# Two-layer vision transformer over image patches with mixture-of-experts routing

A Trainium2 kernel in raw Bass, and a series of changes to it. Each change is traced through the code, then its result is given.

The kernel embeds 592 tokens, held as five row tiles of at most 128 rows, and runs two attention layers, each followed by later stages that include expert routing. TensorE's `rows` writes products to PSUM banks 0 to 3 (for `r_mid` to bank 6 as well) and later transposes the normalised tiles into banks 4 and 5. VectorE's `rows` adds the residual and takes the moments, GpSimd's `roots` raises the variances to the power -0.5, and VectorE then normalises. ScalarE evacuates many of the transposes and evaluates the activation functions. Each engine has its own instruction stream, and only semaphore counts such as `made`, `added`, `var`, `rstd`, `normed`, `turned` and `xt` order one engine against another.

## The inputs

The reference program's inputs, by name, type and shape:

~~~text
x: float32 [16, 3, 96, 96]
L0_tok_W: float32 [256, 768]
L0_tok_b: float32 [256]
L0_tok_cls_token: float32 [1, 1, 256]
L0_tok_pos_embed: float32 [1, 37, 256]
L0_attn_w_kv_down: float32 [256, 128]
L0_attn_w_kv_up: float32 [128, 2048]
L0_attn_w_q: float32 [256, 1024]
L0_attn_w_out: float32 [1024, 256]
L0_ffn_gate_w: float32 [8, 256]
L0_ffn_w_gate: float32 [8, 1024, 256]
L0_ffn_w_up: float32 [8, 1024, 256]
L0_ffn_w_down: float32 [8, 256, 1024]
L1_attn_ln1_g: float32 [256]
L1_attn_ln1_b: float32 [256]
L1_attn_Wq: float32 [256, 1024]
L1_attn_Wk: float32 [256, 1024]
L1_attn_Wv: float32 [256, 1024]
L1_attn_Wo: float32 [1024, 256]
L1_attn_ln2_g: float32 [256]
L1_attn_ln2_b: float32 [256]
L1_attn_Wf1: float32 [256, 1024]
L1_attn_Wf2: float32 [1024, 256]
L1_ffn_norm_scale: float32 [256]
L1_ffn_w_router: float32 [8, 256]
L1_ffn_w_up: float32 [8, 1024, 256]
L1_ffn_w_down: float32 [8, 256, 512]
~~~

## The kernel

This version passes the check below. Parts that the changes do not touch are left out, as marked.

~~~python
from contextlib import ExitStack
import concourse.bass as bass
from concourse import mybir
ALU = mybir.AluOpType
ACT = mybir.ActivationFunctionType
AXX = mybir.AxisListType.X
F32 = mybir.dt.float32
F32R = mybir.dt.float32r
BF16 = mybir.dt.bfloat16
U32 = mybir.dt.uint32
P = 128
IMAGES, D, SEQ = 16, 256, 37
TOK = IMAGES * SEQ
KD = D // P
NG, TG = IMAGES // 2, 2 * SEQ
GROUPS = [(TG * g, TG) for g in range(NG)]
TILES = [(t, min(P, TOK - t)) for t in range(0, TOK, P)]
NT = len(TILES)
EARLY = 2 * P
MEETS = [(t0 // TG, (t0 + size - 1) // TG) for t0, size in TILES]
PARTS = [sum(b - a + 1 for a, b in MEETS[:i]) for i in range(NT + 1)]
HALF = TOK // 2
PD = 768
KP = PD // P
HEADS, DH = 16, 64
HD = HEADS * DH
KH = HD // P
RANK = 128
HU = 8
UNITS = NG * HEADS // HU
LAG = 3
NPM = LAG + 1
EXPERTS = 8
GE = NG * EXPERTS
PICKS = SEQ // EXPERTS * 2
# ... lines 36 to 39 left out
DF = 1024
KF = DF // P
BLOCKS = (2 * TOK + EXPERTS * (P - 1)) // P
LEVELS = -(-TOK // P)
EPS_LN, EPS_RMS, EPS_DEN = 1e-5, 1e-6, 1e-6
SCALE = DH ** -0.5
MASKED = -1e30
W0 = 2 * KD * I0 + K0 * D
W1 = KD * 2 * I1 + K1 * D
BANK = 512
CONST = {}
# ... lines 51 to 55 left out
    CONST[_name] = (_at, _at + _width)
    _at += _width
NCONST = _at
GAIN1, BIAS1, GAIN2, BIAS2, NSCALE = range(5)
VALUE_PIECES = [sum(PARTS[f + 1] - PARTS[f] for f in range(i % 2, i + 1, 2)) for i in range(NT)]
def tiles_of(g):
    return [i for i in range(NT) if MEETS[i][0] <= g <= MEETS[i][1]]
def batches(tiles):
    return [range(i, min(i + 2, len(tiles))) for i in range(0, len(tiles), 2)]
FFN_BATCHES = [range(0, 2)] + [range(i, i + 1) for i in range(2, NT)]
def column_pieces(t0, n):
    out = []
    if t0 < BANK:
        w = min(n, BANK - t0)
        out.append((lambda m: m, lambda m: t0, 0, w))
    if t0 + n > BANK:
        a = max(t0, BANK)
        out.append((lambda m: 2, lambda m: a - BANK + m * (TOK - BANK), a - t0, t0 + n - a))
    return out
def vit_tower(nc, patches_a, patches_b, tok_w, places, add_a, add_b, w_q, w_kvd, w_kvu, w_out, gate_w, w_e0,
              l1_wq, l1_wk, l1_wv, l1_wo, l1_wf1, l1_wf2, params, router, w_e1, consts, out):
    with ExitStack() as ctx:
        base = (nc.sbuf_base + 31) // 32 * 32
        end = nc.sbuf_usable_end
        def put(name, shape, offset, dt=F32):
            size = 4
            for n in shape[1:]:
                size *= n
            return nc.alloc_sbuf_tensor_at(name, shape, dt, offset=offset), offset + (size + 31) // 32 * 32
        def sem(name):
            return ctx.enter_context(nc.semaphore(name))
# ... lines 87 to 125 left out
        B = at
# ... lines 127 to 167 left out
        C = at
# ... lines 169 to 183 left out
        E = at
# ... lines 185 to 224 left out
        ps = ctx.enter_context(nc.psum_tensor("ps", [P, 8, BANK], F32))
        def const(name, rows=P):
            a, z_ = CONST[name]
            return cst[0:rows, a:z_]
# ... lines 229 to 237 left out
        class Rows:
            def __init__(self, name, two=False):
                self.made, self.added = sem(name + "_made"), sem(name + "_added")
                self.var, self.rstd = sem(name + "_var"), sem(name + "_rstd")
# ... lines 242 to 284 left out
        xs = nc.dram_tensor("xs", ((BLOCKS + 2) * P, D), F32, kind="Internal").ap()
        block = ctx.enter_context(nc.Block())
        @block.sync
        def _(sp):
# ... lines 289 to 315 left out
            sp.dma_start(wout[:], w_out).then_inc(d_par, 16)
            sp.dma_start(gw[:], gate_w).then_inc(d_par, 16)
            sp.dma_start(rw[:], router).then_inc(d_par, 16)
            sp.dma_start(par[:], params).then_inc(d_par, 16)
            sp.wait_ge(zeros_set, 1)
            sp.dma_start(xs.rearrange("(n p) d -> p n d", p=P), zeros[:]).then_inc(d_zeroed, 16)
            sp.wait_ge(r_tok.made, NT)
            sp.dma_start(slot0[1][:], w_e0[1]).then_inc(d_e0[1], 16)
            sp.wait_ge(d_zeroed, 16)
            place_values(a0)
            sp.dma_start(slot0[0][:], w_e0[0]).then_inc(d_e0[0], 16)
            sp.wait_ge(r_out0.made, NT)
            sp.dma_start(slot0[2][:], w_e0[2]).then_inc(d_e0[2], 16)
            for e in range(3, EXPERTS):
# ... lines 330 to 337 left out
            for n in range(2):
                sp.dma_start(slot1[n][:], w_e1[n]).then_inc(d_e1[n], 16)
            sp.wait_ge(r_ffn.made, NT)
            for n in range(2, 4):
                sp.dma_start(slot1[n][:], w_e1[n]).then_inc(d_e1[n], 16)
# ... lines 343 to 354 left out
        MID_BANKS = [0, 1, 2, 3, 6]
        GATHER_BANKS = [[7, 6], [4, 5]]
# ... lines 357 to 362 left out
        def chunks(w):
            width = w.shape[2]
            return [(k, slice(c, min(c + BANK, width))) for k in range(w.shape[1]) for c in range(0, width, BANK)]
# ... lines 366 to 371 left out
        WF_CHUNKS = sum(len(chunks(w)) for w, _, _ in parts_f)
# ... lines 373 to 400 left out
        def _(pe):
            def rows(r, tiles, product, src, step_lag=4, first=0, scores=None, ring=range(4)):
                n = len(tiles)
                for s in range(n + step_lag):
                    if first <= s < n:
                        if s >= len(ring):
                            pe.wait_ge(r.added, s - len(ring) + 1)
                        product(s, ps[0:tiles[s][1], ring[s % len(ring)], 0:D]).then_inc(r.made, 1)
                    if s >= step_lag:
                        i = s - step_lag
                        pe.wait_ge(r.normed, i + 1)
                        if i >= 2:
                            pe.wait_ge(r.xt, i - 1)
                        turn(src[0:tiles[i][1], i, :], tiles[i][1], 4 + i % 2).then_inc(r.turned, 1)
                        if scores is not None and i >= 1:
                            pe.wait_ge(r.xt, i)
                            scores(i - 1)
                if scores is not None:
                    pe.wait_ge(r.xt, n)
                    scores(n - 1)
            def router_scores(xt, weights, spans, made):
                def scores(i):
                    for n, (t0, size) in enumerate(spans):
                        if sum(TILES[i]) - TILES[i][1] < t0 + size <= sum(TILES[i]):
                            for k in range(KD):
                                last = nc.tensor.matmul(ps[0:size, 6, n * EXPERTS:(n + 1) * EXPERTS],
                                                        xt[:, k, t0:t0 + size], weights[:, k, :],
                                                        start=(k == 0), stop=(k == KD - 1))
                            last.then_inc(made, 1)
                return scores
# ... lines 431 to 435 left out
            def projections(a, jobs, deps):
                for j, (operands, _) in enumerate(jobs):
                    if j in deps:
                        for s, n in deps[j]:
                            pe.wait_ge(s, n)
                    if j >= 8:
                        pe.wait_ge((a.by_act, a.by_dve)[j % 2], (j - 8) // 2 + 1)
                    n = len(operands)
                    for k, (lhs, rhs) in enumerate(operands):
                        last = nc.tensor.matmul(job_bank(j, lhs, rhs), lhs, rhs, start=(k == 0), stop=(k == n - 1))
                    last.then_inc(a.made, 1)
            def job_bank(j, lhs, rhs):
                return ps[0:lhs.shape[1], j % 8, 0:rhs.shape[1]]
            def attention(a, values, out_rows, tiles, product):
                for s in range(UNITS + LAG + 1):
                    if s < 2 * NT:
                        if s >= 1:
                            pe.wait_ge(a.v, s)
                        operands = values(s // 2, s % 2)
                        for k, (lhs, rhs) in enumerate(operands):
                            last = nc.tensor.matmul(ps[0:TILES[s // 2][1], 7, :], lhs, rhs, start=(k == 0),
                                                    stop=(k == len(operands) - 1))
                        last.then_inc(a.v_made, 1)
                    if s < UNITS:
                        if s >= 2:
                            pe.wait_ge(a.masked, s - 1)
                        gs, hs = s * HU // HEADS, s * HU % HEADS
                        for n in range(HU):
                            m, r = (hs + n) // 2, (hs + n) % 2 * DH
                            cols = slice(gs * TG, (gs + 1) * TG)
                            last = nc.tensor.matmul(
                                ps[0:TG, 2 * (s % 2) + n % 2, n // 2 * TG:(n // 2 + 1) * TG],
                                qt[r:r + DH, m, cols], kt[r:r + DH, m, cols], start=True, stop=True)
                        last.then_inc(a.scored, 1)
                    u = s - LAG - 1
                    g, h0 = u * HU // HEADS, u * HU % HEADS
                    if u >= 0:
                        pe.wait_ge(a.pt, u + 1)
                        for i in tiles_of(g):
                            pe.wait_ge(a.d_v[i % 2], 16 * VALUE_PIECES[i])
                        if u >= 1:
                            pe.wait_ge(a.y, u)
                        for n in range(HU):
                            r = n % 2 * DH
                            last = nc.tensor.matmul(
                                ps[r:r + DH, 6, n // 2 * TG:(n // 2 + 1) * TG],
                                v[0:TG, g, (h0 + n) * DH:(h0 + n + 1) * DH],
                                pt[0:TG, u % 2, place(n) * TG:(place(n) + 1) * TG], start=True, stop=True)
                        last.then_inc(a.y_made, 1)
                    u = s - LAG
                    if 0 <= u < UNITS:
                        pe.wait_ge(a.p, u + 1)
                        if u >= 1:
                            pe.wait_ge(a.pt, u)
                        for n in range(HU):
                            last = nc.tensor.transpose(
                                ps[0:TG, 4 + n // 4, (n % 4) * TG:(n % 4 + 1) * TG],
                                pm[0:TG, u % NPM, n * TG:(n + 1) * TG], ident[0:TG, 0:TG])
                        last.then_inc(a.pt_made, 1)
                    i = s - UNITS
                    if i >= 0:
                        pe.wait_ge(a.masked, UNITS - 1 + i // 2 if i < 2 else UNITS)
                        pe.wait_ge(a.y, units_before(sum(tiles[i])))
                        product(i, ps[0:tiles[i][1], i, 0:D]).then_inc(out_rows.made, 1)
            def units_before(token):
                return -(-token // TG) * (HEADS // HU)
            def product_of(lhs, rhs, blocks, tiles):
                def product(s, dst):
                    t0, size = tiles[s]
                    for k in range(blocks):
                        last = nc.tensor.matmul(dst, lhs[:, k, t0:t0 + size], rhs[:, k, :],
                                                start=(k == 0), stop=(k == blocks - 1))
                    return last
                return product
            pe.wait_ge(d_tok, 32)
            def patch_rows(i, dst):
                t0, size = TILES[i]
                if t0 == EARLY:
                    pe.wait_ge(d_pat[1], 16)
                if i == NT - 1:
                    pe.wait_ge(d_const, 16)
                src, t = (pat_a, t0) if t0 < EARLY else (pat_b, t0 - EARLY)
                for k in range(KP):
                    if i == 0 and k == KP // 2:
                        pe.wait_ge(d_pat[0], 32)
                    nc.tensor.matmul(dst, src[:, k, t:t + size], wtok[:, k, :], start=(k == 0), stop=False)
                if i == 0:
                    pe.wait_ge(addp_set, 1)
                return nc.tensor.matmul(dst, place_of[:, t0:t0 + size], addp[:, 0, :], start=False, stop=True)
            rows(r_tok, TILES, patch_rows, x)
            projections(a0, jobs0, {0: [(w0_split, len(chunks(wkvd)) + len(chunks(wq0))), (r_tok.xt, 3)],
                                    1: [(r_tok.xt, NT)],
                                    2 + KH: [(a0.by_act, 1), (a0.by_dve, 1), (w0_split_up, len(chunks(wkvu)))]})
            pe.wait_ge(a0.by_act, (len(jobs0) + 1) // 2)
            pe.wait_ge(a0.by_dve, len(jobs0) // 2)
            pe.wait_ge(d_par, 64)
            product = product_of(qt, wout, KH, TILES)
            attention(a0, values0, r_out0, TILES, product)
            pe.wait_ge(a0.y, UNITS)
            rows(r_out0, TILES, product, x, first=LAG + 1, scores=router_scores(xt_a, gw, GROUPS, logits0))
            fresh = [True] * 3
            def residual(tiles):
                for i in tiles:
                    t0, size = TILES[i]
                    for m in range(KD):
                        for bank, col, off, w in column_pieces(t0, size):
                            bk = bank(m)
                            nc.tensor.matmul(ps[:, bk, col(m):col(m) + w], h[0:size, i, m * P:(m + 1) * P],
                                             ident[0:size, off:off + w], start=fresh[bk], stop=False,
                                             skip_group_check=True)
                            fresh[bk] = False
            residual(range(0, 2))
# ... lines 548 to 627 left out
            def h2_rows(s, dst):
# ... lines 629 to 633 left out
                return last
            rows(r_mid, TILES, h2_rows, nrm, ring=MID_BANKS)
            projections(a1, jobs1, {0: [(w_split, 2 * KD), (x_split, 3), (h2_set, NT)],
                                    4: [(r_mid.xt, NT)],
                                    KH: [(w_split, 4 * KD)],
                                    len(jobs1) // 2: [(x_split, NT)]})
            pe.wait_ge(w_split, 6 * KD)
            pe.wait_ge(a1.by_act, (len(jobs1) + 1) // 2)
            pe.wait_ge(a1.by_dve, len(jobs1) // 2)
            product = product_of(qt, wo1, KH, TILES)
            attention(a1, values1, r_out1, TILES, product)
            pe.wait_ge(a1.y, UNITS)
            rows(r_out1, TILES, product, nrm, first=LAG + 1)
            pe.wait_ge(r_out1.xt, NT)
            pe.wait_ge(wf_split, WF_CHUNKS)
            for j in range(2 * KF):
                c, m = j // KF, j % KF
                if j % KF == 0:
                    pe.wait_ge(x_split, NT + (NT if c else 3))
                if j >= 8:
                    pe.wait_ge(ffn_act, j - 7)
                operands = in_parts((wf1_hi, wf1_lo), (xb_hi, xb_lo), KD, slice(m * P, (m + 1) * P), half(c))
                for k, (lhs, rhs) in enumerate(operands):
                    last = nc.tensor.matmul(ps[:, j % 8, 0:HALF], lhs, rhs, start=(k == 0),
                                            stop=(k == len(operands) - 1))
                last.then_inc(ffn_made, 1)
            def ffn_rows(i, dst):
                t0, size = TILES[i]
                pe.wait_ge(ffn_act, 2 * KF if i == NT - 1 else KF + 1 + i)
# ... lines 663 to 675 left out
            nc.tensor.matmul(ps[:, 4, 0:NT * EXPERTS], before_bf[:], chosen[:], start=False, stop=True,
                             skip_group_check=True).then_inc(ranked, 1)
            def turn_block(landed):
                pe.wait_ge(d_xblk, landed)
# ... lines 680 to 707 left out
        def _(act):
            def turned(r, dst, gain=None, bias=None, tiles=range(NT)):
                for i in tiles:
                    t0, size = TILES[i]
# ... lines 712 to 715 left out
                    for k in range(KD if gain is not None else 0):
# ... lines 717 to 719 left out
                        else:
                            last = nc.scalar.activation(dst[:, k, t0:t0 + size], src[:, k, :], ACT.Identity,
                                                        scale=par[:, k, gain:gain + 1],
                                                        bias=par[:, k, bias:bias + 1])
                    last.then_inc(r.xt, 1)
            def attention(a, softmax):
                for s in range(UNITS + LAG + 1):
                    if s < 2 * NT:
                        i, n = s // 2, s % 2
                        act.wait_ge(a.v_made, s + 1)
                        if i >= 2 and n == 0:
                            act.wait_ge(a.d_v[i % 2], 16 * VALUE_PIECES[i - 2])
                        nc.scalar.activation(v_rows[0:TILES[i][1], i % 2, n * BANK:(n + 1) * BANK],
                                             ps[0:TILES[i][1], 7, :], ACT.Copy).then_inc(a.v, 1)
                    if s < UNITS:
                        if not softmax and s % 2 == 1:
                            if s == 1:
                                act.wait_ge(d_ffn, 32)
                            (w, hi, _), k, cols = wf_chunks[s // 2]
                            nc.scalar.activation(hi[:, k, cols], w[:, k, cols], ACT.Copy).then_inc(w_high, 1)
                    u = s - LAG - 1
                    if u >= 0:
                        g, m0 = u * HU // HEADS, u * HU % HEADS // 2
                        act.wait_ge(a.y_made, u + 1)
                        nc.scalar.activation(
                            qt[:, m0:m0 + HU // 2, g * TG:(g + 1) * TG],
                            ps[:, 6, 0:4 * TG].rearrange("p (m n) -> p m n", m=4), ACT.Copy).then_inc(a.y, 1)
                    if softmax and 1 <= s <= UNITS:
                        w = s - 1
                        act.wait_ge(a.shifted, w + 1)
                        nc.scalar.activation(pm[0:TG, w % NPM, :], pm[0:TG, w % NPM, :], ACT.Exp).then_inc(a.expd, 1)
                    u = s - LAG
                    if 0 <= u < UNITS:
                        act.wait_ge(a.pt_made, u + 1)
                        if u >= 2:
                            act.wait_ge(a.y_made, u - 1)
                        nc.scalar.activation(
                            pt[0:TG, u % 2, :].rearrange("p (b n) -> p b n", b=2),
                            ps[0:TG, 4:6, 0:4 * TG], ACT.Copy).then_inc(a.pt, 1)
# ... lines 759 to 765 left out
            for i, (t0, size) in enumerate(TILES):
                act.wait_ge(r_tok.turned, i + 1)
                nc.scalar.activation(xa_hi[:, :, t0:t0 + size], turned_tile(i, size), ACT.Copy).then_inc(x0_high, 1)
            for j in range(2):
# ... lines 770 to 779 left out
            for i, (_, size) in enumerate(TILES):
                act.wait_ge(r_out0.normed, i + 1)
                nc.scalar.activation(x_hi[0:size, i, :], x[0:size, i, :], ACT.Copy).then_inc(xg_high, 1)
            act.wait_ge(shifted0, 1)
# ... lines 784 to 804 left out
            act.wait_ge(comb0, EXPERTS)
            nc.scalar.activation(xt_a[:, 0, 0:BANK], ps[:, 0, :], ACT.Copy).then_inc(h2t_set, 1)
            nc.scalar.activation(xt_a[:, :, BANK:TOK],
                                 ps[:, 2, 0:2 * (TOK - BANK)].rearrange("p (m n) -> p m n", m=2),
                                 ACT.Copy).then_inc(h2t_set, 1)
            act.wait_ge(d_par, 64)
            for i, (_, size) in enumerate(TILES):
                act.wait_ge(r_mid.made, i + 1)
                nc.scalar.activation(h2[0:size, i, :], ps[0:size, MID_BANKS[i], 0:D], ACT.Copy).then_inc(h2_set, 1)
            turned(r_mid, xt_b, GAIN1, BIAS1)
            for j in range(len(jobs1)):
# ... lines 816 to 821 left out
                nc.scalar.activation(phi[:, j % 4, 1, :], phi[:, j % 4, 0, :], ACT.Exp,
                                     scale=-1.0).then_inc(a1.expd, 1)
            attention(a1, False)
            turned(r_out1, xt_b, GAIN2, BIAS2)
            for j in range(2 * KF):
                c, m = j // KF, j % KF
                act.wait_ge(ffn_made, j + 1)
                nc.scalar.activation(ft[:, m, c * HALF:(c + 1) * HALF], ps[:, j % 8, 0:HALF],
                                     ACT.Gelu).then_inc(ffn_act, 1)
            for n, tiles in enumerate(FFN_BATCHES):
                act.wait_ge(r_ffn.rstd2, n + 1)
                for i in tiles:
                    size = TILES[i][1]
                    nc.scalar.activation(xn1[0:size, i, :], w_rows[0:size, i, :], ACT.Copy,
                                         scale=stat[0][0:size, i, 9:10]).then_inc(r_ffn.normed, 1)
                turned(r_ffn, xt_b, NSCALE, tiles=tiles)
            act.wait_ge(diff1, 1)
            nc.scalar.activation(picks[:, 3, 0:NT], picks[:, 2, 0:NT], ACT.Exp).then_inc(exped1, 1)
            def load_block(row):
# ... lines 841 to 867 left out
        def _(dve):
            steps = [0]
            def link(ins):
                steps[0] += 1
                ins.then_inc(dve_step, 1)
                dve.wait_ge(dve_step, steps[0])
            def split_x(r):
                for i, (t0, size) in enumerate(TILES):
                    dve.wait_ge(r.xt, i + 1)
                    link(nc.vector.tensor_copy(xb_hi[:, :, t0:t0 + size], xt_b[:, :, t0:t0 + size]))
                    nc.vector.tensor_tensor(xb_lo[:, :, t0:t0 + size], xt_b[:, :, t0:t0 + size],
                                            xb_hi[:, :, t0:t0 + size].bitcast(F32), ALU.subtract).then_inc(x_split, 1)
            def moments(src, tiles, batch, s_, rms=False):
                for i in batch:
                    size = tiles[i][1]
                    last = nc.vector.bn_stats(s_[0:size, i, 0:6], src[0:size, i, :])
                link(last)
                for i in batch:
                    size = tiles[i][1]
                    last = nc.vector.bn_aggr(s_[0:size, i, 6:8], s_[0:size, i, 0:6])
                link(last)
                col = [s_[:, batch[0]:batch[-1] + 1, n] for n in range(12)]
                if rms:
                    link(nc.vector.tensor_tensor(col[10], col[6], col[6], ALU.mult))
                    return nc.vector.scalar_tensor_tensor(col[8], col[7], EPS_RMS, col[10], ALU.add, ALU.add)
                return nc.vector.tensor_scalar(col[8], col[7], EPS_LN, None, ALU.add)
            def normalise(dst, src, tiles, i, s_):
                size = tiles[i][1]
                return nc.vector.tensor_scalar(dst[0:size, i, :], src[0:size, i, :], s_[0:size, i, 6:7],
                                               s_[0:size, i, 9:10], ALU.subtract, ALU.mult)
            def rows(r, tiles, dst, addend, normed, s_, meanwhile=None):
                parts = batches(tiles)
                for s in range(len(parts) + 1):
                    if s < len(parts):
                        for i in parts[s]:
                            size = tiles[i][1]
                            if meanwhile is not None and i == len(tiles) - 2:
                                meanwhile()
                            dve.wait_ge(r.made, i + 1)
                            if addend is None:
                                last = nc.vector.tensor_copy(dst[0:size, i, :], ps[0:size, i % 4, 0:D])
                            else:
                                last = nc.vector.tensor_tensor(dst[0:size, i, :], ps[0:size, i % 4, 0:D],
                                                               addend(i, size), ALU.add)
                            last.then_inc(r.added, 1)
                        dve.wait_ge(r.added, parts[s][-1] + 1)
                        moments(dst, tiles, parts[s], s_).then_inc(r.var, 1)
                    if s >= 1:
                        dve.wait_ge(r.rstd, s)
                        for i in parts[s - 1]:
                            normalise(normed, dst, tiles, i, s_).then_inc(r.normed, 1)
            def attention(a, softmax):
                mask = const("addmask" if softmax else "mulmask", TG)
                for s in range(UNITS + 1):
                    if s < UNITS:
                        b = s % NPM
                        probs = pm[0:TG, b, :]
                        probs3 = probs.rearrange("p (h t) -> p h t", h=HU)
                        dve.wait_ge(a.scored, s + 1)
                        if s >= NPM:
                            dve.wait_ge(a.pt_made, s - NPM + 1)
                        for n in range(2):
                            dst = probs3[:, 4 * n:4 * n + 4, :]
                            src = ps[0:TG, 2 * (s % 2) + n, 0:4 * TG].rearrange("p (h t) -> p h t", h=4)
                            over = mask.unsqueeze(1).broadcast_to([TG, 4, TG])
                            if softmax:
                                last = nc.vector.scalar_tensor_tensor(dst, src, SCALE, over, ALU.mult, ALU.add)
                            else:
                                last = nc.vector.tensor_tensor(dst, src, over, ALU.mult)
                        last.then_inc(a.masked, 1)
                        dve.wait_ge(a.masked, s + 1)
                        if softmax:
                            nc.vector.tensor_reduce(att_small[0:TG, 0, b, 0, :], probs3, AXX, ALU.max)\
                                .then_inc(a.maxed, 1)
                        else:
                            link(nc.vector.tensor_reduce(att_small[0:TG, 1, b, 0, :], probs3, AXX, ALU.add))
                            link(nc.vector.tensor_scalar(att_small[0:TG, 1, b, 1, :], att_small[0:TG, 1, b, 0, :],
                                                         EPS_DEN, None, ALU.max))
                            nc.vector.reciprocal(att_small[0:TG, 1, b, 2, :], att_small[0:TG, 1, b, 1, :])\
                                .then_inc(a.summed, 1)
                    if softmax and s >= 1:
                        b = (s - 1) % NPM
                        dve.wait_ge(a.expd, s)
                        link(nc.vector.tensor_reduce(att_small[0:TG, 0, b, 1, :],
                                                     pm[0:TG, b, :].rearrange("p (h t) -> p h t", h=HU), AXX, ALU.add))
                        nc.vector.reciprocal(att_small[0:TG, 0, b, 2, :], att_small[0:TG, 0, b, 1, :])\
                            .then_inc(a.summed, 1)
# ... lines 955 to 957 left out
            nc.vector.memset(zeros[:], 0.0).then_inc(zeros_set, 1)
            dve.wait_ge(stats_set, len(stat) + 1)
            dve.wait_ge(d_add, 48)
            nc.vector.tensor_tensor(addp[:, 0, :], addp[:, 0, :], addp[:, 1, :], ALU.add).then_inc(addp_set, 1)
            def low_parts0():
                n = 0
# ... lines 964 to 970 left out
            for i, (t0, size) in enumerate(TILES):
                dve.wait_ge(x0_high, i + 1)
                nc.vector.tensor_tensor(xa_lo[:, :, t0:t0 + size], turned_tile(i, size),
                                        xa_hi[:, :, t0:t0 + size].bitcast(F32), ALU.subtract).then_inc(r_tok.xt, 1)
            for j in range(2):
                dve.wait_ge(lat_high, j + 1)
# ... lines 977 to 987 left out
            rows(r_out0, TILES, h, lambda s, n: h[0:n, s, :], x, stat[1])
            dve.wait_ge(logits0, NG)
            lg = ps[0:TG, 6, 0:GE].rearrange("p (g e) -> p g e", g=NG)
            r3 = [rsm[0:TG, n, :].rearrange("p (g e) -> p g e", g=NG) for n in range(4)]
# ... lines 992 to 999 left out
            nc.vector.tensor_tensor(r3[2], r3[1], small2.unsqueeze(2).broadcast_to([TG, NG, EXPERTS]),
                                    ALU.mult).then_inc(affinity_set, 1)
            dve.wait_ge(affinity_made, 1)
            affs = aff[0:GE, 16:16 + TG]
# ... lines 1004 to 1042 left out
            for e in range(EXPERTS + 1):
                for half_ in range(2):
                    if e < EXPERTS:
# ... lines 1046 to 1048 left out
                        nc.vector.tensor_tensor(
                            hid0[:, e % 3, 4 * half_:4 * half_ + 4, :].rearrange("p k t -> p (k t)"),
                            sg0[:, half_, :], ps[:, 5 + 2 * half_, :], ALU.mult).then_inc(hid0_set, 1)
                    if e >= 1 and half_ == 0:
                        dve.wait_ge(down0, e)
# ... lines 1054 to 1060 left out
            dve.wait_ge(comb0, EXPERTS)
            nc.vector.tensor_copy(xt_a[:, 1, 0:BANK], ps[:, 1, :]).then_inc(h2t_set, 1)
            parts = batches(TILES)
            for s in range(len(parts) + 2):
                if s < len(parts):
                    dve.wait_ge(h2_set, parts[s][-1] + 1)
                    moments(h2, TILES, parts[s], stat[2]).then_inc(r_mid.var, 1)
                if 1 <= s <= len(parts):
                    dve.wait_ge(r_mid.rstd, s)
                    for i in parts[s - 1]:
                        last = normalise(z, h2, TILES, i, stat[2])
                    link(last)
                    moments(z, TILES, parts[s - 1], stat[3]).then_inc(r_mid.var2, 1)
                if s >= 2:
                    dve.wait_ge(r_mid.rstd2, s - 1)
                    for i in parts[s - 2]:
                        normalise(nrm, z, TILES, i, stat[3]).then_inc(r_mid.normed, 1)
            split_x(r_mid)
            for j, (_, dst) in enumerate(jobs1):
                done = (a1.by_act, a1.by_dve)[j % 2]
                dve.wait_ge(a1.expd, j + 1)
                nc.vector.scalar_tensor_tensor(dst, job_result(j, dst), 1.0, phi[:, j % 4, 1, :],
                                               ALU.add, ALU.max).then_inc(done, 1)
            attention(a1, False)
            rows(r_out1, TILES, z, lambda s, n: z[0:n, s, :], nrm, stat[4])
            split_x(r_out1)
            for i, (_, size) in enumerate(TILES):
                last = nc.vector.tensor_tensor(h2[0:size, i, :], z[0:size, i, :], h2[0:size, i, :], ALU.add)
            link(last)
            for j in range(2 * KF):
                cols, m = half(j // KF), j % KF
                dve.wait_ge(ffn_act, j + 1)
                link(nc.vector.tensor_copy(ft_hi[:, m, cols], ft[:, m, cols]))
                nc.vector.tensor_tensor(ft_lo[:, m, cols], ft[:, m, cols], ft_hi[:, m, cols].bitcast(F32),
                                        ALU.subtract).then_inc(ft_split, 1)
            for s in range(len(FFN_BATCHES) + 1):
                if s < len(FFN_BATCHES):
                    for i in FFN_BATCHES[s]:
                        size = TILES[i][1]
                        dve.wait_ge(r_ffn.made, i + 1)
                        nc.vector.tensor_tensor(h2[0:size, i, :], ps[0:size, i % 4, 0:D], h2[0:size, i, :],
                                                ALU.add).then_inc(r_ffn.added, 1)
                    dve.wait_ge(r_ffn.added, FFN_BATCHES[s][-1] + 1)
                    moments(h2, TILES, FFN_BATCHES[s], stat[5]).then_inc(r_ffn.var, 1)
                if s >= 1:
                    dve.wait_ge(r_ffn.rstd, s)
                    for i in FFN_BATCHES[s - 1]:
                        last = normalise(w_rows, h2, TILES, i, stat[5])
                    link(last)
                    moments(w_rows, TILES, FFN_BATCHES[s - 1], stat[0], rms=True).then_inc(r_ffn.var2, 1)
            sc = g_rows[:, 1, :]
            link(nc.vector.memset(sc, 0.0))
            dve.wait_ge(logits1, NT)
            last_size = TILES[-1][1]
            nc.vector.tensor_copy(sc[:, 0:(NT - 1) * 8], ps[:, 6, 0:(NT - 1) * 8])
            link(nc.vector.tensor_copy(sc[0:last_size, (NT - 1) * 8:NT * 8], ps[0:last_size, 6, (NT - 1) * 8:NT * 8]))
            tops = picks[:, 0, :].rearrange("p (i n) -> p i n", i=NT)
            sc3 = sc.rearrange("p (i n) -> p i n", i=NT)
            for i in range(NT):
# ... lines 1120 to 1126 left out
            shape = [P, NT, EXPERTS]
            rk = [rank[:, n, :].rearrange("p (i n) -> p i n", i=NT) for n in range(6)]
            full = (NT - 1) * EXPERTS
            for n in range(2):
                last = nc.vector.tensor_tensor(rk[n], const("experts").unsqueeze(1).broadcast_to(shape),
                                               idf1[:, :, n:n + 1].broadcast_to(shape), ALU.is_equal)
            link(last)
            nc.vector.tensor_tensor(chosen[:, 0:full], rank[:, 0, 0:full], rank[:, 1, 0:full], ALU.add)
            nc.vector.tensor_tensor(chosen[0:last_size, full:], rank[0:last_size, 0, full:],
                                    rank[0:last_size, 1, full:], ALU.add).then_inc(chosen_set, 1)
            nc.vector.tensor_tensor(picks[:, 2, 0:NT], tops[:, :, 1], tops[:, :, 0], ALU.subtract).then_inc(diff1, 1)
            dve.wait_ge(ranked, 1)
            used, last_block, first_block = [g_rows[:, n, 0:EXPERTS] for n in range(3)]
            shape_l = [P, EXPERTS, LEVELS]
            more = rank[:, 2, :].rearrange("p (e l) -> p e l", e=EXPERTS)
            link(nc.vector.tensor_tensor(more, ps[:, 4, NT * EXPERTS:(NT + 1) * EXPERTS].unsqueeze(2)
                                         .broadcast_to(shape_l), const("filled").unsqueeze(1).broadcast_to(shape_l),
                                         ALU.is_gt))
            link(nc.vector.tensor_reduce(used, more, AXX, ALU.add))
            link(nc.vector.tensor_tensor_scan(last_block, ones[:, 0:EXPERTS], used, 0.0, ALU.mult, ALU.add))
            link(nc.vector.tensor_tensor(first_block, last_block, used, ALU.subtract))
            nc.vector.tensor_copy(bounds[:, 0, :], first_block)
            nc.vector.tensor_copy(bounds[:, 1, :], last_block).then_inc(bounds_set, 1)
            link(nc.vector.scalar_tensor_tensor(
                rk[3], first_block.unsqueeze(1).broadcast_to(shape), float(P),
                ps[:, 4, 0:NT * EXPERTS].rearrange("p (i n) -> p i n", i=NT), ALU.mult, ALU.add))
            for n in range(2):
                last = nc.vector.tensor_tensor(rk[4 + n], rk[3], rk[n], ALU.mult)
            link(last)
            for n in range(2):
                last = nc.vector.tensor_reduce(picks[:, 4, n * NT:(n + 1) * NT], rk[4 + n], AXX, ALU.add)
            link(last)
            place_a, place_b = picks[:, 4, 0:NT], picks[:, 4, NT:2 * NT]
            nc.vector.tensor_tensor(pos[:, 0, :], place_a, place_b, ALU.min)
            nc.vector.tensor_tensor(pos[:, 1, :], place_a, place_b, ALU.max).then_inc(pos_set, 1)
# ... lines 1162 to 1193 left out
            for i, (_, size) in enumerate(TILES):
                dve.wait_ge(d_high[i], 16)
                nc.vector.scalar_tensor_tensor(
                    orow[0:size, i, :], picked[0:size, 1, i, :], picks[0:size, 5, NT + i:NT + i + 1],
                    s_sum[0:size, i, :], ALU.mult, ALU.add).then_inc(out_set, 1)
        @block.gpsimd
        def _(pool):
            for s_ in stat:
                nc.gpsimd.memset(s_[:], 1.0).then_inc(stats_set, 1)
            nc.gpsimd.memset(neg_half[:], -0.5).then_inc(stats_set, 1)
            pool.wait_ge(stats_set, len(stat) + 1)
            def roots(var, rstd, s_):
                for n, b in enumerate(batches(TILES)):
                    root(n, b, var, rstd, s_)
            def root(n, b, var, rstd, s_):
                pool.wait_ge(var, n + 1)
                nc.gpsimd.tensor_tensor(s_[:, b[0]:b[-1] + 1, 9], s_[:, b[0]:b[-1] + 1, 8],
                                        neg_half[:].broadcast_to([P, len(b)]), ALU.pow).then_inc(rstd, 1)
            def attention(a, softmax):
                shape = [TG, HU, TG]
                for s in range(UNITS + 2):
                    if not softmax and s % 2 == 0 and s >= 2:
                        (w, hi, lo), k, cols = wf_chunks[s // 2 - 1]
                        pool.wait_ge(w_high, 6 * KD + s // 2)
                        nc.gpsimd.tensor_tensor(lo[:, k, cols], w[:, k, cols], hi[:, k, cols].bitcast(F32),
                                                ALU.subtract).then_inc(wf_split, 1)
                    if s >= 2:
                        b = (s - 2) % NPM
                        p3 = pm[0:TG, b, :].rearrange("p (h t) -> p h t", h=HU)
                        pool.wait_ge(a.summed, s - 1)
                        nc.gpsimd.tensor_tensor(p3, p3, att_small[0:TG, 0 if softmax else 1, b, 2, :].unsqueeze(2)
                                                .broadcast_to(shape), ALU.mult).then_inc(a.p, 1)
                    if softmax and s < UNITS:
                        p3 = pm[0:TG, s % NPM, :].rearrange("p (h t) -> p h t", h=HU)
                        pool.wait_ge(a.maxed, s + 1)
                        nc.gpsimd.tensor_tensor(p3, p3, att_small[0:TG, 0, s % NPM, 0, :].unsqueeze(2)
                                                .broadcast_to(shape), ALU.subtract).then_inc(a.shifted, 1)
            def low_parts(part, before, made, done):
                w, hi, lo = part
# ... lines 1233 to 1239 left out
            roots(r_out0.var, r_out0.rstd, stat[1])
            pool.wait_ge(r_out0.turned, NT)
            for i, (_, size) in enumerate(TILES):
                pool.wait_ge(xg_high, i + 1)
                nc.gpsimd.tensor_tensor(x_lo[0:size, i, :], x[0:size, i, :], x_hi[0:size, i, :].bitcast(F32),
                                        ALU.subtract).then_inc(xg_split, 1)
            def two(r, parts, s_a, s_b):
                for s in range(len(parts) + 1):
                    if s < len(parts):
                        root(s, parts[s], r.var, r.rstd, s_a)
                    if s >= 1:
                        root(s - 1, parts[s - 1], r.var2, r.rstd2, s_b)
            low_parts(parts1[0], 0, w_high, w_split)
            low_parts(parts1[1], 2 * KD, w_high, w_split)
            two(r_mid, batches(TILES), stat[2], stat[3])
            low_parts(parts1[2], 4 * KD, w_high, w_split)
            attention(a1, False)
            roots(r_out1.var, r_out1.rstd, stat[4])
            two(r_ffn, FFN_BATCHES, stat[5], stat[0])
            pool.wait_ge(d_zeroed, 16)
            pool.wait_ge(pos_set, 1)
            for n in range(2):
                for i, (_, size) in enumerate(TILES):
                    nc.gpsimd.indirect_dma_start(
                        out=xs, out_offset=bass.IndirectOffsetOnAxis(ap=pos[0:size, n, i:i + 1], axis=0),
                        in_=xn1[0:size, i, :], in_offset=None).then_inc(d_sorted[n], 16)
            pool.sem_inc(d_y, 16)
            for n, done in enumerate((d_low, None)):
                pool.wait_ge(stored, n + 1)
                for i, (_, size) in enumerate(TILES):
                    nc.gpsimd.indirect_dma_start(
                        out=picked[0:size, n, i, :], out_offset=None, in_=xs,
# ... lines 1272 to 1294 left out
def kernel(**inputs):
# ... lines 1296 to 1313 left out
    E = EXPERTS
# ... lines 1315 to 1336 left out
    args = [nc.dram_tensor(k, v.shape, _mybir.dt.from_np(v.dtype), kind="ExternalInput").ap()
            for k, v in arrays.items()]
    args.append(nc.dram_tensor("out_rows", (TOK, D), F32, kind="ExternalOutput").ap())
# ... lines 1340 to 1343 left out
~~~

## The check

Each version is built for the chip and then run in the instruction-level simulator with its race detector on. The run must end, and the outputs must be finite and agree with the reference within bounds. A version can fail by a data race (a PSUM bank conflict among them), a semaphore race, a deadlock, NaN or inf, wrong values, a read of memory that it has not written, or a refusal by the build. The simulator fills memory that was never written with NaN and refuses most reads of bytes that still belong to an earlier tile.

## Change 1, to the kernel above

~~~diff
--- before.py
+++ after.py
@@ -62,7 +62,7 @@
     return [i for i in range(NT) if MEETS[i][0] <= g <= MEETS[i][1]]
 def batches(tiles):
     return [range(i, min(i + 2, len(tiles))) for i in range(0, len(tiles), 2)]
-FFN_BATCHES = [range(0, 2)] + [range(i, i + 1) for i in range(2, NT)]
+STREAM = [range(0, 2)] + [range(i, i + 1) for i in range(2, NT)]
 def column_pieces(t0, n):
     out = []
     if t0 < BANK:
@@ -512,7 +512,7 @@
                 t0, size = TILES[i]
                 if t0 == EARLY:
                     pe.wait_ge(d_pat[1], 16)
-                if i == NT - 1:
+                if i == NT - 2:
                     pe.wait_ge(d_const, 16)
                 src, t = (pat_a, t0) if t0 < EARLY else (pat_b, t0 - EARLY)
                 for k in range(KP):
@@ -522,7 +522,7 @@
                 if i == 0:
                     pe.wait_ge(addp_set, 1)
                 return nc.tensor.matmul(dst, place_of[:, t0:t0 + size], addp[:, 0, :], start=False, stop=True)
-            rows(r_tok, TILES, patch_rows, x)
+            rows(r_tok, TILES, patch_rows, x, step_lag=3)
             projections(a0, jobs0, {0: [(w0_split, len(chunks(wkvd)) + len(chunks(wq0))), (r_tok.xt, 3)],
                                     1: [(r_tok.xt, NT)],
                                     2 + KH: [(a0.by_act, 1), (a0.by_dve, 1), (w0_split_up, len(chunks(wkvu)))]})
@@ -532,7 +532,7 @@
             product = product_of(qt, wout, KH, TILES)
             attention(a0, values0, r_out0, TILES, product)
             pe.wait_ge(a0.y, UNITS)
-            rows(r_out0, TILES, product, x, first=LAG + 1, scores=router_scores(xt_a, gw, GROUPS, logits0))
+            rows(r_out0, TILES, product, x, step_lag=2, first=LAG + 1, scores=router_scores(xt_a, gw, GROUPS, logits0))
             fresh = [True] * 3
             def residual(tiles):
                 for i in tiles:
@@ -650,6 +650,8 @@
                 c, m = j // KF, j % KF
                 if j % KF == 0:
                     pe.wait_ge(x_split, NT + (NT if c else 3))
+                if j == 4:
+                    pe.wait_ge(r_out1.xt, NT)
                 if j >= 8:
                     pe.wait_ge(ffn_act, j - 7)
                 operands = in_parts((wf1_hi, wf1_lo), (xb_hi, xb_lo), KD, slice(m * P, (m + 1) * P), half(c))
@@ -828,7 +830,7 @@
                 act.wait_ge(ffn_made, j + 1)
                 nc.scalar.activation(ft[:, m, c * HALF:(c + 1) * HALF], ps[:, j % 8, 0:HALF],
                                      ACT.Gelu).then_inc(ffn_act, 1)
-            for n, tiles in enumerate(FFN_BATCHES):
+            for n, tiles in enumerate(STREAM):
                 act.wait_ge(r_ffn.rstd2, n + 1)
                 for i in tiles:
                     size = TILES[i][1]
@@ -896,7 +898,7 @@
                 return nc.vector.tensor_scalar(dst[0:size, i, :], src[0:size, i, :], s_[0:size, i, 6:7],
                                                s_[0:size, i, 9:10], ALU.subtract, ALU.mult)
             def rows(r, tiles, dst, addend, normed, s_, meanwhile=None):
-                parts = batches(tiles)
+                parts = STREAM
                 for s in range(len(parts) + 1):
                     if s < len(parts):
                         for i in parts[s]:
@@ -1093,21 +1095,21 @@
                 link(nc.vector.tensor_copy(ft_hi[:, m, cols], ft[:, m, cols]))
                 nc.vector.tensor_tensor(ft_lo[:, m, cols], ft[:, m, cols], ft_hi[:, m, cols].bitcast(F32),
                                         ALU.subtract).then_inc(ft_split, 1)
-            for s in range(len(FFN_BATCHES) + 1):
-                if s < len(FFN_BATCHES):
-                    for i in FFN_BATCHES[s]:
+            for s in range(len(STREAM) + 1):
+                if s < len(STREAM):
+                    for i in STREAM[s]:
                         size = TILES[i][1]
                         dve.wait_ge(r_ffn.made, i + 1)
                         nc.vector.tensor_tensor(h2[0:size, i, :], ps[0:size, i % 4, 0:D], h2[0:size, i, :],
                                                 ALU.add).then_inc(r_ffn.added, 1)
-                    dve.wait_ge(r_ffn.added, FFN_BATCHES[s][-1] + 1)
-                    moments(h2, TILES, FFN_BATCHES[s], stat[5]).then_inc(r_ffn.var, 1)
+                    dve.wait_ge(r_ffn.added, STREAM[s][-1] + 1)
+                    moments(h2, TILES, STREAM[s], stat[5]).then_inc(r_ffn.var, 1)
                 if s >= 1:
                     dve.wait_ge(r_ffn.rstd, s)
-                    for i in FFN_BATCHES[s - 1]:
+                    for i in STREAM[s - 1]:
                         last = normalise(w_rows, h2, TILES, i, stat[5])
                     link(last)
-                    moments(w_rows, TILES, FFN_BATCHES[s - 1], stat[0], rms=True).then_inc(r_ffn.var2, 1)
+                    moments(w_rows, TILES, STREAM[s - 1], stat[0], rms=True).then_inc(r_ffn.var2, 1)
             sc = g_rows[:, 1, :]
             link(nc.vector.memset(sc, 0.0))
             dve.wait_ge(logits1, NT)
@@ -1203,7 +1205,7 @@
             nc.gpsimd.memset(neg_half[:], -0.5).then_inc(stats_set, 1)
             pool.wait_ge(stats_set, len(stat) + 1)
             def roots(var, rstd, s_):
-                for n, b in enumerate(batches(TILES)):
+                for n, b in enumerate(STREAM):
                     root(n, b, var, rstd, s_)
             def root(n, b, var, rstd, s_):
                 pool.wait_ge(var, n + 1)
@@ -1255,7 +1257,7 @@
             low_parts(parts1[2], 4 * KD, w_high, w_split)
             attention(a1, False)
             roots(r_out1.var, r_out1.rstd, stat[4])
-            two(r_ffn, FFN_BATCHES, stat[5], stat[0])
+            two(r_ffn, STREAM, stat[5], stat[0])
             pool.wait_ge(d_zeroed, 16)
             pool.wait_ge(pos_set, 1)
             for n in range(2):
~~~

The change renames `FFN_BATCHES` to `STREAM`, uses it in the vector `rows` and in `roots`, shortens `step_lag` for `r_tok` and `r_out0`, waits for `d_const` one tile earlier, and adds an `r_out1.xt` wait at `j == 4`. Two things are to be checked: whether every `r.normed` count awaited is reachable from products already issued, and whether `d_const` is awaited before the first `turn` reads `ident`.

`STREAM` cuts the five tiles into `range(0, 2)` and three single tiles. Vector `rows` normalises part `s - 1` only after reading part `s`, so `r.normed` 1 and 2 need `r.made` 3, count 3 needs 4, and counts 4 and 5 need 5. `roots` walks the same four parts, one `rstd` for each `var`. For `r_tok`, TensorE awaits `normed` 1 at `s = 3` with four products issued, and the later counts with all five issued. For `r_out0`, `attention` has issued products 0 to 3; counts 1 and 2 are awaited at `s = 2` and `s = 3`, and product 4 precedes the wait for 3 at `s = 4`. `scores` also awaits `r.xt` 1 at `s = 3`, which follows ScalarE's read of tile 0 and needs no later product. `r_out1` keeps the default lag, so product 4 precedes all its `normed` waits. Every count is reachable.

In `patch_rows`, `if i == NT - 2:` selects tile 3, whose product comes at `s = 3`. The same trip then runs `turn` for tile 0, the first transpose. `pe.wait_ge(d_const, 16)` stands ahead of it in TensorE's stream, so `ident` has landed when it is read. The wait added at `j == 4` repeats `pe.wait_ge(r_out1.xt, NT)`, which TensorE has already passed.

Verdict: it passes the check.

Result: the version passed the check.

## Change 2, on top of change 1

~~~diff
--- before.py
+++ after.py
@@ -512,7 +512,7 @@
                 t0, size = TILES[i]
                 if t0 == EARLY:
                     pe.wait_ge(d_pat[1], 16)
-                if i == NT - 2:
+                if i == NT - 1:
                     pe.wait_ge(d_const, 16)
                 src, t = (pat_a, t0) if t0 < EARLY else (pat_b, t0 - EARLY)
                 for k in range(KP):
@@ -643,8 +643,7 @@
             product = product_of(qt, wo1, KH, TILES)
             attention(a1, values1, r_out1, TILES, product)
             pe.wait_ge(a1.y, UNITS)
-            rows(r_out1, TILES, product, nrm, first=LAG + 1)
-            pe.wait_ge(r_out1.xt, NT)
+            rows(r_out1, TILES, product, nrm, step_lag=2, first=LAG + 1)
             pe.wait_ge(wf_split, WF_CHUNKS)
             for j in range(2 * KF):
                 c, m = j // KF, j % KF
~~~

The change moves the `d_const` wait in `patch_rows` from tile `NT - 2` to `NT - 1`, gives `rows(r_out1, ...)` a `step_lag` of 2, and removes the `r_out1.xt` wait after it. Two things are to be checked: whether ScalarE has read the `r_out1` transposes in banks 4 and 5 before feed-forward matmuls overwrite them, and whether `d_const` is awaited before the first `r_tok` transpose reads `ident`.

`rows` puts the transposes of tile `i` in bank `4 + i % 2`, so tile 3 ends in bank 5 and tile 4 in bank 4, and ScalarE's `turned` raises `r_out1.xt` once per tile. Feed-forward job `j` writes bank `j % 8`, so jobs 0 to 3 stay in banks 0 to 3. The version it starts from has `if j == 4:` with `pe.wait_ge(r_out1.xt, NT)`, all five reads, ahead of the jobs in banks 4 and 5. This place holds.

`rows(r_tok, TILES, patch_rows, x, step_lag=3)` issues product 3 at `s = 3` and, in the same trip, `turn` for tile 0. Under `if i == NT - 1:` the `d_const` wait belongs to tile 4, whose product comes at `s = 4`. That first `turn` is held by `pe.wait_ge(r.normed, i + 1)`, a chain through `made`, `var` and `rstd`; `d_tok` and `d_pat` count other transfers. Their landing does not cover the constants. The transpose reads `ident` while its load is unordered against it.

Verdict: it fails with a data race.

Result: the version failed with a data race.

~~~text
RaceCondition: Single-core race (core 0)
READ(cst_49) without proper synchronization with prior op WRITE(cst_49) that updates d_const to 16, but this READ only waited on d_const >= 0. The prior op is SDMA packets on HWDGE queue of SP (qSPDynamicHW) engines 0,1,2,3,4,5,6,7,8,9,10,11,12,13,14,15 (#8 on engine 0).
Prior Instruction I-169 :  SP DMACopy out=[dt.float32@cst_49_set:[[1032, 128], [1, 1032]]] in=[dt.float32@consts_set:[[1032, 128], [1, 1032]]] queue=qSPDynamicHW mode=Copy oob_is_err=True cce_op=AluOpType.bypass single_packet=False ant_dge_precooked=True  update:S[d_const]+=16
[cut]
~~~

## Change 3, on top of change 1

~~~diff
--- before.py
+++ after.py
@@ -522,7 +522,7 @@
                 if i == 0:
                     pe.wait_ge(addp_set, 1)
                 return nc.tensor.matmul(dst, place_of[:, t0:t0 + size], addp[:, 0, :], start=False, stop=True)
-            rows(r_tok, TILES, patch_rows, x, step_lag=3)
+            rows(r_tok, TILES, patch_rows, x)
             projections(a0, jobs0, {0: [(w0_split, len(chunks(wkvd)) + len(chunks(wq0))), (r_tok.xt, 3)],
                                     1: [(r_tok.xt, NT)],
                                     2 + KH: [(a0.by_act, 1), (a0.by_dve, 1), (w0_split_up, len(chunks(wkvu)))]})
@@ -532,7 +532,7 @@
             product = product_of(qt, wout, KH, TILES)
             attention(a0, values0, r_out0, TILES, product)
             pe.wait_ge(a0.y, UNITS)
-            rows(r_out0, TILES, product, x, step_lag=2, first=LAG + 1, scores=router_scores(xt_a, gw, GROUPS, logits0))
+            rows(r_out0, TILES, product, x, first=LAG + 1, scores=router_scores(xt_a, gw, GROUPS, logits0))
             fresh = [True] * 3
             def residual(tiles):
                 for i in tiles:
@@ -643,8 +643,7 @@
             product = product_of(qt, wo1, KH, TILES)
             attention(a1, values1, r_out1, TILES, product)
             pe.wait_ge(a1.y, UNITS)
-            rows(r_out1, TILES, product, nrm, first=LAG + 1)
-            pe.wait_ge(r_out1.xt, NT)
+            rows(r_out1, TILES, product, nrm, step_lag=2, first=LAG + 1)
             pe.wait_ge(wf_split, WF_CHUNKS)
             for j in range(2 * KF):
                 c, m = j // KF, j % KF
~~~

The change returns `r_tok` and `r_out0` to the default `step_lag`, gives `rows(r_out1, ...)` a `step_lag` of 2, and removes the `r_out1.xt` wait that followed it. Two things are to be checked: whether each `r_out1.normed` count awaited depends only on products already issued, and whether ScalarE has read the transposes in banks 4 and 5 before feed-forward matmuls overwrite them.

`attention(a1, values1, r_out1, TILES, product)` issues products 0 to 3 in its last four trips, and `rows` issues product 4 at `s = 4`, after `r.added` 1. With `step_lag=2`, TensorE awaits `normed` 1 to 5 at `s` = 2 to 6, having issued 4, 4, 5, 5 and 5 products. Vector `rows` works through `STREAM`, one part ahead of its normalising, and needs 3, 3, 4, 5 and 5 products for those counts. No wait depends on a later product. At the default lag of 4, `r_tok` starts its transposes at `s = 4`, one trip after tile 3's `d_const` wait.

The last transposes sit in bank 5 (tile 3) and bank 4 (tile 4). Feed-forward job `j` writes bank `j % 8`, so jobs 0 to 3 use banks 0 to 3. The version it starts from keeps `if j == 4:` with `pe.wait_ge(r_out1.xt, NT)`. ScalarE raises `xt` after its reads of each tile, so count 5 covers both banks before jobs 4 and 5 write them. ScalarE's `turned(r_out1, xt_b, GAIN2, BIAS2)` precedes its Gelu loop, so the count does not depend on those jobs.

Verdict: it passes the check.

Result: the version passed the check.

## Change 4, to the kernel above

~~~diff
--- before.py
+++ after.py
@@ -643,8 +643,7 @@
             product = product_of(qt, wo1, KH, TILES)
             attention(a1, values1, r_out1, TILES, product)
             pe.wait_ge(a1.y, UNITS)
-            rows(r_out1, TILES, product, nrm, first=LAG + 1)
-            pe.wait_ge(r_out1.xt, NT)
+            rows(r_out1, TILES, product, nrm, step_lag=2, first=LAG + 1)
             pe.wait_ge(wf_split, WF_CHUNKS)
             for j in range(2 * KF):
                 c, m = j // KF, j % KF
~~~

The change gives `rows(r_out1, ...)` on TensorE a `step_lag` of 2 and removes the `r_out1.xt` wait between it and the `wf_split` wait. Two things are to be checked: whether each `r_out1.normed` count awaited can be reached from products already issued under the vector `rows` batches, and whether ScalarE has read the transposes in banks 4 and 5 before feed-forward matmuls write those banks.

`batches(TILES)` gives tiles 0 and 1, tiles 2 and 3, then tile 4, and vector `rows` normalises one part after reading the next. `normed` 1 and 2 therefore need four products, and 3 to 5 need all five. `attention` has issued products 0 to 3 when TensorE awaits counts 1 and 2 at `s = 2` and `s = 3`. Product 4 goes out at `s = 4`, ahead of the wait for count 3 in that trip. Every count is reachable.

Tile 4 is transposed into bank 4, and ScalarE reads it in `turned(r_out1, xt_b, GAIN2, BIAS2)`, which then raises `xt` to 5. In `rows`, TensorE's last `pe.wait_ge(r.xt, i - 1)` has `i = 4` and asks for 3. At `j = 0` it awaits `x_split` 8: five from `split_x(r_mid)` and three from `split_x(r_out1)`, which again implies `xt` 3. `wf_split` counts weight chunks, and `ffn_act` is awaited only from `j = 8`. Job 4 then writes `ps[:, j % 8, 0:HALF]`, bank 4, unordered against ScalarE's read of tile 4. The Trainium skill's PSUM page says the hardware does not arbitrate such a pair. Job 5 meets tile 3 in bank 5 likewise, one job later.

Verdict: it fails with a data race.

Result: the version failed with a data race.

~~~text
PsumBankConflict: PSUM bank conflict (core 0): PE WRITE(ps) and the earlier Activation READ(ps) both use PSUM bank 4, partitions 0-31, and nothing orders them: the earlier instruction is Activation instruction #273 and engine PE is only synchronized with Activation instructions through #269. Two engines may not access one 2048-byte PSUM bank within the same 32-partition quadrant at the same time, reads included and whether or not their bytes overlap (here partitions 0-127 on Activation and 0-127 on PE): the bank is one single-ported RAM per partition and the hardware does not arbitrate. On trn2 the NEFF runs to completion and NRT reports TRAINIUM_NC_ERROR_TYPE_PSUM_COLLISION (NRT_EXEC_COMPLETED_WITH_ERR, code 1004), a colliding read can return corrupted data and a colliding Activation or DVE write is mostly dropped; measured for every pairing of a PE write, an Activation read or write and a DVE read or write in one block, clean across quadrants and across banks. Order the two with a semaphore wait, or put them on different banks. (neuron-cc's scheduler fences such pairs, in a pass concourse does not run; Tile serializes the accesses to each PSUM bank.)
[cut]
~~~
